# A change to a kernel

A Trainium2 kernel in raw Bass. Each change is traced through the code before it is run; then its result is given, and at the end why.

## The inputs

From the reference program:

~~~python
kernel_name = 'mk_flamingo_gated_d1_seqx_r4_4389c5'
~~~

The reference program's inputs, by name, type and shape:

~~~text
x: float32 [8, 256, 256]
ctx_1024: float32 [8, 256, 256]
mask_BxS2_bf1: bool [8, 256]
mask_BxSxS2_bf1: bool [8, 256, 256]
g_xattn: float32 [1]
g_ffn: float32 [1]
L0_xattn_Wq: float32 [256, 256]
L0_xattn_Wk: float32 [256, 256]
L0_xattn_Wv: float32 [256, 256]
L0_xattn_Wo: float32 [256, 256]
L0_xattn_bo: float32 [256]
L0_ffn_clip_x: float32 [1]
L0_ffn_clip_down: float32 [1]
L0_ffn_w_gate: float32 [704, 256]
L0_ffn_w_up: float32 [704, 256]
L0_ffn_w_down: float32 [256, 704]
~~~

## The kernel

This version passes the check below. Parts that the changes do not touch are left out, as marked.

~~~python
from contextlib import ExitStack
import concourse.bass as bass
from concourse import mybir
P = 128
ALU = mybir.AluOpType
ACT = mybir.ActivationFunctionType
AX = mybir.AxisListType
F32 = mybir.dt.float32
BF16 = mybir.dt.bfloat16
U8 = mybir.dt.uint8
MAGIC = 12582912.0
QMAX = 127.0
MASKED = 1e30
EPS = 1e-5
class Chain:
    def __init__(self, engine, sem):
        self.engine, self.sem, self.base, self.n = engine, sem, 0, 0
    def then(self, instruction):
        instruction.then_inc(self.sem, 1)
        self.n += 1
        return self.base + self.n
    def wait(self):
        self.engine.wait_ge(self.sem, self.base + self.n)
    def step(self, instruction):
        self.then(instruction)
        self.wait()
    def loop(self, i, per_iteration):
        self.before = self.base + self.n
        self.per = per_iteration
        self.base, self.n = self.before + i * per_iteration, 0
    def end(self, iterations):
        assert self.n == self.per, (self.n, self.per)
        self.base, self.n = self.before + iterations * self.per, 0
def flamingo_block(nc, x, ctx_in, mask_rows, mask_full, g_xattn, g_ffn, Wq, Wk, Wv, Wo, bo,
                   clip_x, clip_down, w_gate, w_up, w_down, out):
    B, S, E = x.shape
    I = w_gate.shape[0]
    H = 16
    D = E // H
    EC = E // P
    QC = S // P
    NT = B * QC
    T = B * S
    IC = -(-I // P)
    ILAST = I - (IC - 1) * P
    GROUPS = H // 4
    TERM_GROUPS = ((0, 3, 0), (3, 2, 1), (5, 1, 2))
    HI, MID, LO = (0, 2), (1, 1), (2, 0)
    KR = 6 * D
    KM = KR + 2
    HH = H // 2
    NB = S // 32
    NCH = 4
    CW = T // NCH
    CT = CW // P
    ONTO = 5
    AHEAD = 2
    PE_AT = {"max_tr": 1, ("pv", 1): H + 1, ("out", 1): 2 * H + 3, "next_max_tr": 9, ("pv", 0): 9,
             ("out", 0): H + 11}
    DVE_AT = {("row_max", 0): 3 * H + 12, ("turn", 1): H + 4, ("rec", 1): H + 5, ("scale", 1): H + 5, ("back", 1): H + 6,
              ("stats", 0): 2 * H + 12, ("stats", 1): 2 * H + 12, ("turn", 0): 12,
              ("rec", 0): 13, ("means", 0): 2 * H + 13, ("scale", 0): 13, ("back", 0): 14}
    ACT_AT = {"max": 1, ("scaled", 1): 2 * H + 3, "next_max": 9, ("scaled", 0): H + 11}
    PE_LAST = {"max_tr": 1, ("pv", 1): H + 1, ("out", 1): 2 * H + 2, ("out", 0): H + 6, ("out", 2): H + 7, ("pv", 0): 9}
    ACT_LAST = {"max": 1, ("scaled", 1): 2 * H + 2, ("scaled", 0): H + 6, ("scaled", 2): H + 7}
    RING, LAST = ([slot for h in range(H) for slot in (("exp", h), *(what for what, at in places.items() if at % H == h
                                                                   and what[0] != "pv"))]
                  for places in (PE_AT, PE_LAST))
    RING += [None] * (-len(RING) % 3)
    POOL_CHUNKS, DVE_CHUNKS = (1, 4), (0, 2, 3, 5)
    SCALE = float(D) ** -0.5
    assert E == 2 * P and S == 2 * P and D == 16 and CW == 512
    scratch = nc.dram_tensor("qk_parts", (B, 10, E, S), BF16).ap()
    x_dram = x.rearrange("b (c p) e -> p (b c) e", p=P)
    ctx_dram = ctx_in.rearrange("b (c p) e -> p (b c) e", p=P)
    out_dram = out.rearrange("b (c p) e -> p (b c) e", p=P)
    with ExitStack() as stack:
        def sb(name, shape, dt=F32):
            return stack.enter_context(nc.sbuf_tensor(name, shape, dt))
        def pb(name, shape, dt=F32):
            return stack.enter_context(nc.psum_tensor(name, shape, dt))
        def sem(name):
            return stack.enter_context(nc.semaphore(name))
# ... lines 84 to 103 left out
        max_parts = sb("max_parts", [HH, 2, 2, S], BF16)
        rec = sb("rec", [P, 2, NB])
        stats1 = sb("stats1", [P, 2, QC, 6])
        mv1 = sb("mv1", [P, 2, QC, 2])
# ... lines 108 to 114 left out
        row_max = sb("row_max", [P, NT])
# ... lines 116 to 139 left out
        used = [0]
        def part(size, first=False):
            used[0] = size if first else used[0] + size
            assert used[0] <= 8192
            return arena[:, used[0] - size:used[0]]
# ... lines 145 to 149 left out
        resid = sb("resid", [P, 2, 2, EC * S])
        turned = part(2 * S, True).rearrange("p (g j r) -> p g j r", g=2, j=NB)
        att = part(S).rearrange("p (j g d) -> p j g d", j=NB, g=2)
        att_t = part(2 * EC * S).rearrange("p (a c s) -> p a c s", a=2, c=EC)
        out_scaled = part(QC * E).rearrange("p (c e) -> p c e", c=QC)
# ... lines 155 to 180 left out
        gate_ready, carrier = sem("gate_ready"), sem("carrier")
        all_ready, full_counted, full_ready = sem("all_ready"), sem("full_counted"), sem("full_ready")
        stats_done, rstd_done, xn_ready = sem("stats_done"), sem("rstd_done"), sem("xn_ready")
        xt_done, ct_done = sem("xt_done"), sem("ct_done")
        xn_t_ready, ctx_t_ready = sem("xn_t_ready"), sem("ctx_t_ready")
        q_done, k_done, v_done = sem("q_done"), sem("k_done"), sem("v_done")
        hi_done, mid_done, lo_done = sem("hi_done"), sem("mid_done"), sem("lo_done")
        res_done = sem("res_done")
        v_stored = sem("v_stored")
        w_scaled, w_rounded, w_whole = sem("w_scaled"), sem("w_rounded"), sem("w_whole")
        wq_tr, wq_ready = sem("wq_tr"), sem("wq_ready")
        diag_ready, diag_done, wd_scale_ready = sem("diag_ready"), sem("diag_done"), sem("wd_scale_ready")
        a_done, max_done = sem("a_done"), sem("max_done")
        mt_done, mf_done, mp_done = sem("mt_done"), sem("mf_done"), sem("mp_done")
        s_done, exp_done = sem("s_done"), sem("exp_done")
        v_ready = sem("v_ready")
        pv_done, turn_done = sem("pv_done"), sem("turn_done")
        at_done = sem("at_done")
        wo_done, x_res_ready, x2_done = sem("wo_done"), sem("x_res_ready"), sem("x2_done")
        out_scaled_done = sem("out_scaled_done")
        means_done, hat_done = sem("means_done"), sem("hat_done")
        row_done = sem("row_done")
        rs2_ready, amax_part, amax_spread, scale_ready = (
            sem("rs2_ready"), sem("amax_part"), sem("amax_spread"), sem("scale_ready"))
        poison_sum, x_over_scale, last_hat = sem("poison_sum"), sem("x_over_scale"), sem("last_hat")
        xq_ready, xq_tr, xq_t_ready = sem("xq_ready"), sem("xq_tr"), sem("xq_t_ready")
        pool_h_done, up_copied, pool_x = sem("pool_h_done"), sem("up_copied"), sem("pool_x")
        gate_done, up_done, silu_done, h_done = sem("gate_done"), sem("up_done"), sem("silu_done"), sem("h_done")
        pad_zero, h_scale_ready = sem("pad_zero"), sem("h_scale_ready")
        y_rounded, y_free, hq_ready = sem("y_rounded"), sem("y_free"), sem("hq_ready")
        down_done, y_scaled, x2_stored = sem("down_done"), sem("y_scaled"), sem("x2_stored")
        out_last, summed, row_sum, stored_act = sem("out_last"), sem("summed"), sem("row_sum"), sem("stored_act")
        dve_chain, pool_chain = sem("dve_chain"), sem("pool_chain")
        G, CLIP, TG, EXPC, SIG = (scal[:, n:n + 2] for n in (0, 2, 4, 6, 8))
        AMAX, S_X, INV_X, HMAX, S_H, INV_H, OUT_S, PSUM_, PALL, TMP, TMP2 = (scal[:, n:n + 1] for n in range(10, 21))
        block = stack.enter_context(nc.Block())
        def tiles(b):
            return slice(QC * b, QC * b + QC) if isinstance(b, int) else bass.ds(b * QC, QC)
        def tile(t):
            return slice(t, t + 1) if isinstance(t, int) else bass.ds(t, 1)
        def probabilities(h):
            return p_first[:, h] if h < HH else p_second[:, h - HH]
        def ring_of(b):
            return LAST if isinstance(b, int) and b == B - 1 else RING
        def ring_bank(b, what):
            return bank_a[:, ring_of(b).index(what) % 3]
        def ring_free(b, what, known):
            ring = ring_of(b)
            i = ring.index(what)
            while True:
# ... lines 231 to 234 left out
                if known < 0:
                    return (mf_done, 1) if i % 3 == 2 else None
                before = ring[i]
                if before == "max_tr":
# ... lines 239 to 245 left out
        def at_head(places, h, b, p, known=B, ahead=True):
            return [(what, b - at // H if at >= H else b, (p, 1 - p)[at // H % 2]) for what, at in places.items()
                    if at % H == h and at // H <= known and (ahead or "next" not in what)]
        def w_load(queue, n, w):
            queue.dma_start(w_rows[:, n], w.rearrange("(c p) e -> p c e", p=P)).then_inc(w_in[n], 16)
        def ctx_load(queue, b):
            if b >= 2:
                queue.wait_ge(ct_done, b - 1)
            queue.dma_start(ctx_rows[:, b % 2], ctx_dram[:, tiles(b)]).then_inc(c_in[b % 2], 16)
        def product_free(n, c):
            if c in POOL_CHUNKS:
                return pool_h_done, 2 * n + (c // 3 + 1)
            return h_done, 4 * n + (DVE_CHUNKS.index(c) + 1)
        def hats(n):
            return v_all[:, n * CT:(n + 1) * CT].rearrange("p t e -> p (t e)")
        def alone(engine):
            engine.sem_inc(carrier, 1)
        def pairs(engine, first, last, step):
            with engine.Fori(0, (last - first + 1) // 2) as i:
                step(i * 2 + first, first % 2, i)
                step(i * 2 + (first + 1), 1 - first % 2, i)
        @block.sync
        def _(sp):
            def x_load(b):
                if b >= 2:
                    sp.wait_ge(x_in[b % 2], 16 * (b // 2))
                sp.dma_start(x_rows[:, tiles(b)], x_dram[:, tiles(b)]).then_inc(x_in[b % 2], 16)
# ... lines 273 to 295 left out
            def stack_load(b, p, quarter):
                h = slice(4 * quarter, 4 * quarter + 4)
                for at, n, k in TERM_GROUPS:
                    pair = scratch[tile(b), 0:2 * (3 + k)].rearrange("a (w k) (d h) s -> (a k d) w h s", w=2, h=H)
                    sp.dma_start(qk_st[at * D:(at + n) * D, :, p, h], pair[0:n * D, :, h]
                                 ).then_inc(stack_in[p][quarter], 16)
            def max_rows(b, p, half):
                sp.wait_ge(mp_done, 2 * b + half + 1)
                for k in range(2):
                    sp.dma_start(q_st[KR + k:KR + k + 1, p, HH * half:HH * half + HH],
                                 max_parts[:, half, k]).then_inc(max_in[half], 16)
# ... lines 307 to 321 left out
            def step(b, p, i=None, ahead=True, after=True):
                max_rows(b, p, 1)
                if isinstance(b, int) and b < 2:
                    sp.wait_ge(parts_out[p], 16 + 16 * B // 2)
                for quarter in range(4):
                    if quarter == 2 and ahead:
                        max_rows(b + 1, 1 - p, 0)
                    if after:
                        sp.wait_ge(s_done, H * b + 4 * quarter + 4)
                        stack_load(b + 2, p, quarter)
# ... lines 332 to 349 left out
        def _(pool):
# ... lines 351 to 362 left out
            def rstd(y, var, v, t, out):
                alone(pool)
                chain.step(pool.tensor_scalar(v, var, EPS, None, ALU.add))
                chain.step(pool.tensor_tensor(y, v, minus_half[:], ALU.pow))
                chain.step(pool.tensor_tensor(t, v, y, ALU.mult))
                chain.step(pool.tensor_tensor(v, t, y, ALU.mult))
                alone(pool)
                chain.step(pool.tensor_scalar(t, v, -0.5, 1.5, ALU.mult, ALU.add))
                alone(pool)
                return pool.tensor_tensor(out, y, t, ALU.mult)
            def project_rstd(b, p, i=None):
                pool.wait_ge(stats_done, b + 1)
                rstd(rs1[:, p], mv1[:, p, :, 1], newton[:, 0], newton[:, 1], rs1[:, p]).then_inc(rstd_done, 1)
            def lo_parts(b, p):
                for w in range(2):
                    pool.wait_ge(mid_done, 2 * b + w + 1)
                    pool.tensor_tensor(parts[:, p, w, LO[w]], resid[:, p, w], parts[:, p, w, MID[w]],
                                       ALU.subtract).then_inc(lo_done, 1)
            def project(b, p, i=None):
                project_rstd(b + 3, 1 - p)
                lo_parts(b, p)
# ... lines 384 to 396 left out
            for f in range(EC):
                for k in range(EC):
                    cols = slice(k * P, (k + 1) * P)
                    done = pool.tensor_copy(w_rows[:, 0, f, cols].rearrange("p (n g d) -> p n g d", n=4, g=2),
                                            w_rows[:, 3, f, cols].rearrange("p (g n d) -> p n g d", g=2, n=4))
            done.then_inc(wo_ordered, 1)
            def v_copy(b, p):
                alone(pool)
                pool.tensor_copy(v_cur[:, p, :, :, 0:D],
                                 v_all[:, tiles(b)].rearrange("p c (h d) -> p c h d", h=H)).then_inc(v_ready, 1)
            def max_split(b, half):
                pool.wait_ge(mf_done, 2 * b + half + 1)
                alone(pool)
                chain.step(pool.tensor_copy(max_parts[:, half, 0], max_f[:, half]))
                pool.tensor_tensor(max_parts[:, half, 1], max_f[:, half], max_parts[:, half, 0],
                                   ALU.subtract).then_inc(mp_done, 1)
            def second_rstd(b, p):
                pool.wait_ge(means_done, b + 1)
                alone(pool)
                rstd(newton[:, 2], mv2_now[:, p, :, 1], newton[:, 0], newton[:, 1], rs2[:, tiles(b)]).then_inc(rs2_ready, 1)
            def hat(b, p):
                pool.wait_ge(v_ready, b + 1)
                chain.step(pool.tensor_scalar(minus_mean[:], mv2_now[:, p, :, 0], -1.0, 0.0, ALU.mult, ALU.add))
                pool.wait_ge(rs2_ready, b + 2)
                for c in range(QC):
                    t = tile(b * QC + c)
                    done = pool.tensor_scalar(v_all[:, t].squeeze(1), x_rows[:, t].squeeze(1), minus_mean[:, c:c + 1],
                                              rs2[:, t], ALU.add, ALU.mult)
                done.then_inc(hat_done, 1)
            def residual(b, c):
                pool.wait_ge(x_res_ready, b + 1)
                pool.wait_ge(out_scaled_done, QC * b + c + 1)
                t = tile(b * QC + c)
                pool.tensor_tensor(x_rows[:, t].squeeze(1), x_rows[:, t].squeeze(1), out_scaled[:, c], ALU.add
                                   ).then_inc(x2_done, 1)
            def add_bias(b):
                pool.tensor_tensor(x_rows[:, tiles(b)], x_rows[:, tiles(b)],
                                   tg_bo[:].unsqueeze(1).to_broadcast([P, QC, E]), ALU.add
                                   ).then_inc(x_res_ready, 1)
            def step(b, p):
                if b:
                    pool.wait_ge(max_in[1], 32 * b)
                max_split(b, 1)
                add_bias(b)
                if b:
                    pool.wait_ge(pv_done, GROUPS * b)
                v_copy(b + 1, 1 - p)
                if b >= 2:
                    residual(b - 2, 1)
                pool.wait_ge(max_in[0], 32 * (b + 1))
                max_split(b + 1, 0)
                if b:
                    residual(b - 1, 0)
                if b >= 2:
                    second_rstd(b - 2, p)
                    hat(b - 2, p)
            project(4, 0)
            lo_parts(5, 1)
            pool.wait_ge(v_stored, 2)
            pool.wait_ge(consts, 1)
            v_copy(0, 0)
            lo_parts(6, 0)
            max_split(0, 0)
            lo_parts(7, 1)
            pool.wait_ge(tg_ready, 1)
            pool.wait_ge(v_stored, B + 1)
            for b in range(B - 1):
                step(b, b % 2)
            pool.wait_ge(max_in[1], 32 * (B - 1))
            max_split(B - 1, 1)
            add_bias(B - 1)
            residual(B - 3, 1)
# ... lines 469 to 479 left out
            def over_scale(n):
                pool.tensor_scalar(xq[:, n % 2].rearrange("p t e -> p (t e)"), hats(n), INV_X, MAGIC, ALU.mult, ALU.add
                                   ).then_inc(pool_x, 1)
            pool.wait_ge(scale_ready, 1)
# ... lines 484 to 486 left out
            for n in range(NCH):
                for m, c in enumerate(POOL_CHUNKS):
                    pool.wait_ge(silu_done, n * IC + c + 4)
                    pool.wait_ge(up_copied, 2 * n + m + 1)
                    pool.tensor_tensor(h_all[:, c, n * CW:(n + 1) * CW], up_scaled[:], silu[:, 1], ALU.mult
                                       ).then_inc(pool_h_done, 1)
                    if n == 0 and m == 0:
# ... lines 494 to 504 left out
        def _(act):
# ... lines 506 to 510 left out
            def weight_copy(n):
                act.wait_ge(w_tr, n + 1)
                src = spare[n % 2][:].rearrange("p (c f) -> p c f", c=EC)
                if n < 2:
                    for c in range(EC):
                        done = act.activation(w_t[:, n, c].rearrange("p (d h) -> p d h", d=D),
                                              src[:, c].rearrange("p (h d) -> p d h", d=D), ACT.Copy)
                else:
                    done = act.activation(w_t[:, n], src, ACT.Copy)
                done.then_inc(w_ready, 1)
            def xt_copy(b, p):
                act.wait_ge(xt_done, b + 1)
                act.activation(xn_t[:, p], bank_b[:, p], ACT.Copy).then_inc(xn_t_ready, 1)
# ... lines 524 to 548 left out
            act.wait_ge(consts, 3)
            def max_copy(b, half, start=False):
                act.wait_ge(mt_done, 2 * b + half + 1)
                if not start:
                    act.wait_ge(mp_done, 2 * b + half - 1)
                src = bank_m if start and not half else ring_bank(b - 1 + half, "max_tr" if half else "next_max_tr")
                act.activation(max_f[:, half], src[0:HH, 0:S], ACT.Copy).then_inc(mf_done, 1)
# ... lines 556 to 558 left out
            def round_weights(first, last):
                if last > first:
                    act.wait_ge(w_scaled, 1)
                for rows, n, r in weight_pieces[first:last]:
                    act.activation(rows, rows, ACT.Identity, scale=w_inv[0:r, n:n + 1], bias=magic[0:r]
                                   ).then_inc(w_rounded, 1)
            def mask_biases(b):
                act.wait_ge(mask_in, 16)
                t = bass.ds(b * (2 * QC), 2 * QC)
                act.activation(mask_bias[:, t], mask_u8[:, t], ACT.Identity, scale=MASKED, bias=minus_masked[:]
                               ).then_inc(mask_ready, 1)
            def project_and_mask(b, p, j):
                project(b, p, j)
                mask_biases(b)
            pairs(act, 0, 3, project_and_mask)
            act.wait_ge(small_in, 80)
            act.activation(TG, G, ACT.Tanh).then_inc(tanhs, 1)
            act.activation(EXPC, CLIP, ACT.Exp, scale=-1.0).then_inc(tanhs, 1)
            project(4, 0, 2)
            act.wait_ge(ffn_w_in, 80)
# ... lines 579 to 582 left out
            def exp(b, h):
                act.wait_ge(s_done, H * b + h + 1)
                if b:
                    act.wait_ge(pv_done, GROUPS * (b - 1) + h // 4 + 1)
                act.activation(probabilities(h), ring_bank(b, ("exp", h)).rearrange("p (c s) -> p c s", c=QC), ACT.Exp,
                               scale=SCALE).then_inc(exp_done, 1)
            def scaled_out(b, c, bank):
                act.wait_ge(wo_done, QC * b + c + 1)
                if b:
                    act.wait_ge(x2_done, QC * (b - 1) + c + 1)
                t = b * QC + c
                act.activation(out_scaled[:, c], bank[:, 0:E], ACT.Copy, scale=gate_x[:, t:t + 1]
                               ).then_inc(out_scaled_done, 1)
            def ffn_weights(n):
# ... lines 597 to 609 left out
                else:
                    act.activation(wd_t[0:ILAST, IC - 1], bank[0:ILAST, 0:E], ACT.Copy).then_inc(wq_ready, 1)
            def other(what, b, of, start=False):
                if what == "max":
                    max_copy(b, 1, start)
                elif what == "next_max":
                    max_copy(b + 1, 0)
                else:
                    scaled_out(of, min(what[1], 1), ring_bank(b, ("out", what[1])))
            def step(b, p, ahead=True):
                if b == 0:
                    act.wait_ge(parts_out[0], 16 + 16 * B // 2)
                for h in range(H):
                    exp(b, h)
                    for what, of, _ in at_head(ACT_AT if ahead else ACT_LAST, h, b, p, b, ahead):
                        other(what, b, of, b == 0)
                    if h == 3 and 1 <= b < 7:
                        round_weights(b + 7, b + 8)
                    if not ahead and h >= 11:
                        ffn_weights(h - 11)
# ... lines 630 to 643 left out
            def first_xq_copy(half):
                act.wait_ge(xq_tr, half + 1)
                cols = slice(half * 2 * P, (half + 1) * 2 * P)
                act.activation(xq_t[:, :, cols], spare[half][:].bitcast(BF16).rearrange("p (k t) -> p k t", k=EC)[:, :, cols],
                               ACT.Copy).then_inc(xq_t_ready, 1)
            def xq_copy(n):
                act.wait_ge(xq_tr, n + 2)
                act.activation(xq_t[:, :, bass.ds(n * CW, CW)],
                               bank_m[:].bitcast(BF16).rearrange("p (k t) -> p k t", k=EC), ACT.Copy
                               ).then_inc(xq_t_ready, 1)
            def silus(n, copy=True):
                for c in range(IC):
# ... lines 656 to 659 left out
                    act.activation(silu[0:r, c % 3], bank_b[0:r, c % 3], ACT.Silu,
                                   scale=w_scale_x[0:r, c:c + 1]).then_inc(silu_done, 1)
                    if c in POOL_CHUNKS:
                        act.wait_ge(up_done, u + 1)
# ... lines 664 to 675 left out
            with act.Fori(0, NCH) as n:
                for q in range(CT):
                    t = n * CT + q
                    act.wait_ge(y_free, t + 1)
                    act.activation(h_round[:, q], h_all[:, :, bass.ds(t * P, P)], ACT.Identity,
                                   scale=INV_H, bias=magic[:]).then_inc(y_rounded, 1)
            act.wait_ge(out_last, 2)
            act.dma_start(out_dram[:, T // P - 1], x_rows[:, T // P - 1]).then_inc(stored_act, 16)
            act.wait_ge(stored_act, 16)
        @block.vector
        def _(dve):
# ... lines 687 to 693 left out
            def stats(b, p, j):
                dve.wait_ge(x_in[p], j * 16 + 16)
                alone(dve)
                for c in range(QC):
                    chain.then(dve.bn_stats(stats1[:, p, c], x_rows[:, tile(b * QC + c)]))
                chain.wait()
                alone(dve)
                for c in range(QC):
                    done = dve.bn_aggr(mv1[:, p, c], stats1[:, p, c])
                done.then_inc(stats_done, 1)
            def normalise(b, p):
                dve.wait_ge(rstd_done, b + 1)
                for c in range(QC):
                    done = dve.tensor_scalar(xn[:, p, c], x_rows[:, tile(b * QC + c)].squeeze(1),
                                             mv1[:, p, c, 0:1], rs1[:, p, c:c + 1], ALU.subtract, ALU.mult)
                done.then_inc(xn_ready, 1)
            def ctx_copy(b, p):
                dve.wait_ge(ct_done, b + 1)
                dve.tensor_copy(ctx_t[:, p], bank_b[:, 2 + p]).then_inc(ctx_t_ready, 1)
            def maxima(b, p, h, bank):
                dve.wait_ge(a_done, H * b + h + 1)
                dve.tensor_reduce(neg_max[:, p, :, h], bank.rearrange("p (c s) -> p c s", c=QC),
                                  axis=AX.X, op=ALU.max, negate=True).then_inc(max_done, 1)
            def project(b, p, j, xs=True, st=True):
                if xs:
                    normalise(b + 2, p)
                if st:
                    stats(b + 3, 1 - p, j + 1 + p)
                for w in range(2):
                    dve.wait_ge(hi_done, 2 * b + w + 1)
                    dve.tensor_tensor(resid[:, p, w], bank_a[:, w], parts[:, p, w, HI[w]], ALU.subtract
                                      ).then_inc(res_done, 1)
                if xs:
                    ctx_copy(b + 2, p)
            def mask_sums(n):
                dve.wait_ge(mask_in, 16)
                t = bass.ds(n * (NT // 4), NT // 4)
                chain.then(dve.tensor_reduce(mask_sum[:, t], mask_u8[:, t], axis=AX.X, op=ALU.add))
            def weight_amax(g):
                dve.wait_ge(ffn_w_in, 80)
                chain.then(dve.tensor_reduce(w_amax[:, bass.ds(g * IC, IC - 1)], wgu_rows[:, tile(g), 0:IC - 1].squeeze(1),
                                             axis=AX.X, op=ALU.max, apply_absolute_value=True))
                chain.then(dve.tensor_reduce(w_amax[0:ILAST, bass.ds(g * IC + (IC - 1), 1)],
                                             wgu_rows[0:ILAST, tile(g), IC - 1].squeeze(1),
                                             axis=AX.X, op=ALU.max, apply_absolute_value=True))
# ... lines 739 to 756 left out
            dve.tensor_copy(pad_f[:], pad_u8[:]).then_inc(pad_ready, 1)
            chain.wait()
            dve.tensor_reduce(mask_all[:], mask_sum[:], axis=AX.X, op=ALU.min).then_inc(all_ready, 1)
            project(4, 0, 2)
            dve.wait_ge(full_counted, 1)
            chain.step(dve.tensor_tensor(poison[:], mask_sum[:], bank_m[:, 0:NT], ALU.min))
            dve.tensor_copy(full_rows[:], bank_m[:, NT:NT + 1]).then_inc(full_ready, 1)
            dve.wait_ge(tanhs, 2)
            dve.tensor_scalar(tg_bo[:], tg_bo[:], TG[:, 0:1], None, ALU.mult).then_inc(tg_ready, 1)
            chain.step(dve.tensor_scalar(EXPC, EXPC, 1.0, None, ALU.add))
            chain.then(dve.reciprocal(SIG, EXPC))
            chain.step(dve.reciprocal(poison[:], poison[:]))
            chain.step(dve.tensor_scalar(poison[:], poison[:], 0.0, None, ALU.mult))
            dve.tensor_reduce(PSUM_, poison[:], axis=AX.X, op=ALU.add).then_inc(poison_sum, 1)
            dve.tensor_scalar(gate_x[:], poison[:], TG[:, 0:1], None, ALU.add).then_inc(gate_ready, 1)
            chain.step(dve.tensor_reduce(w_amax[:, 2 * IC:], wd_rows[:], axis=AX.X, op=ALU.max, apply_absolute_value=True))
            chain.step(dve.tensor_scalar(w_scale[:], w_amax[:], 1.0 / QMAX, None, ALU.mult))
            dve.reciprocal(w_inv[:], w_scale[:]).then_inc(w_scaled, 1)
            project(5, 1, 2, st=False)
            def project_and_maxima(b, p, first):
                for w in range(2):
                    maxima(0, 0, first + 2 * w, bank_b[:, 2 * w])
                    maxima(0, 0, first + 2 * w + 1, bank_b[:, 2 * w + 1])
                    dve.wait_ge(hi_done, 2 * b + w + 1)
                    dve.tensor_tensor(resid[:, p, w], bank_a[:, w], parts[:, p, w, HI[w]], ALU.subtract
                                      ).then_inc(res_done, 1)
                for h in range(first + 4, first + HH):
                    maxima(0, 0, h, bank_b[:, h % 4])
            project_and_maxima(6, 0, 0)
            project_and_maxima(7, 1, HH)
            def turn(b, pair, g=slice(0, 2)):
                dve.wait_ge(pv_done, GROUPS * b + 2 * pair + g.stop)
                done = dve.transpose(turned[:, g].rearrange("p g j r -> p (g j r)"), bank_o[:, g.start * S:g.stop * S])
                done.then_inc(turn_done, 1)
            def reciprocals(b, pair, g=slice(0, 2), turns=1):
                dve.wait_ge(turn_done, 2 * b + pair + turns)
                chain.then(dve.reciprocal(rec[:, g], turned[:, g, :, D]))
            def scale_heads(g=slice(0, 2)):
                chain.wait()
                chain.then(dve.tensor_tensor(att[:, :, g].rearrange("p j g d -> p g j d"), turned[:, g, :, 0:D],
                                             rec[:, g].unsqueeze(3).to_broadcast([P, g.stop - g.start, NB, D]),
                                             ALU.mult))
            def back(b, p, pair):
                chain.wait()
                if pair == 0 and not (isinstance(b, int) and b < 2):
                    dve.wait_ge(wo_done, QC * (b - 1))
                dve.transpose(att_t[:, p, pair], att[:].rearrange("p j g d -> p (j g d)")).then_inc(at_done, 1)
            def residual(b):
                dve.wait_ge(x_res_ready, b + 1)
                for c in range(QC):
                    t = b * QC + c
                    dve.wait_ge(wo_done, QC * b + c + 1)
                    dve.scalar_tensor_tensor(x_rows[:, t], bank_b[:, 2 + c, 0:E], gate_x[:, t:t + 1],
                                             x_rows[:, t], ALU.mult, ALU.add).then_inc(x2_done, 1)
            def row_stats(b, c):
                dve.wait_ge(x2_done, QC * (b + 1))
                alone(dve)
                chain.then(dve.bn_stats(stats2[:, c], x_rows[:, tile(b * QC + c)]))
            def row_means(b, p):
                chain.wait()
                if not (isinstance(b, int) and b == 0):
                    dve.wait_ge(hat_done, b)
                alone(dve)
                for c in range(QC):
                    done = dve.bn_aggr(mv2_now[:, p, c], stats2[:, c])
                done.then_inc(means_done, 1)
            def row_maxima(b):
                dve.wait_ge(hat_done, b + 2)
                dve.tensor_reduce(row_max[:, tiles(b)], v_all[:, tiles(b)], axis=AX.X, op=ALU.max,
                                  apply_absolute_value=True).then_inc(row_done, 1)
            def last_row_maxima():
                dve.wait_ge(means_done, B)
                dve.wait_ge(v_ready, B)
                for c in range(QC):
                    chain.then(dve.tensor_scalar(v_all[:, (B - 1) * QC + c], x_rows[:, (B - 1) * QC + c],
                                                 mv2_now[:, 1, c, 0:1], None, ALU.subtract))
                chain.wait()
                dve.tensor_reduce(row_max[:, tiles(B - 1)], v_all[:, tiles(B - 1)], axis=AX.X, op=ALU.max, apply_absolute_value=True
                                  ).then_inc(row_done, 1)
            def whole_weights(u):
                ranges = ((wgu_b[:, 0, 0:IC - 1], wgu_rows[:, 0, 0:IC - 1]), (wgu_b[:, 1, 0:IC - 1], wgu_rows[:, 1, 0:IC - 1]),
                          (wgu_b[0:ILAST, :, IC - 1], wgu_rows[0:ILAST, :, IC - 1]), (wd_b[:], wd_rows[:]))
                if u == 0:
                    dve.wait_ge(w_rounded, 2 * IC + EC)
                if u < 3:
                    for whole, rounded in ranges[u:u + 1] if u < 2 else ranges[2:]:
                        chain.then(dve.tensor_scalar(whole, rounded, -MAGIC, None, ALU.add))
                if u == 3:
                    chain.wait()
                    for whole, _ in ranges:
                        done = dve.tensor_scalar(whole, whole, QMAX, -QMAX - 1, ALU.min, ALU.max)
                    done.then_inc(w_whole, 1)
                if u == 4:
                    for c in range(EC):
                        done = dve.tensor_scalar(wd_diag[:, c], ident_f[:], w_scale[:, 2 * IC + c:2 * IC + c + 1],
                                                 None, ALU.mult)
                    done.then_inc(diag_ready, 1)
            def other(what, b, p):
                if what[0] == "row_max":
                    row_maxima(b)
                elif what[0] == "means":
                    row_means(b, p)
                elif what[0] == "stats":
                    row_stats(b, what[1])
                elif what[0] == "turn":
                    turn(b, what[1])
                elif what[0] == "rec":
                    reciprocals(b, what[1])
                elif what[0] == "scale":
                    scale_heads()
                else:
                    back(b, p, what[1])
            def step(b, p, known=B):
                for h in range(H):
                    for what, of, q in at_head(DVE_AT, h, b, p, known):
                        other(what, of, q)
                    maxima(b + 1, 1 - p, h, bank_b[:, h % 4])
            def groups(b, pair, g=slice(0, 2), turns=1):
                turn(b, pair, g)
                reciprocals(b, pair, g, turns)
                scale_heads(g)
            def statistics(b):
                row_stats(b, 0)
                row_stats(b, 1)
                row_means(b, b % 2)
            def last_step():
                whole_weights(0)
                groups(B - 2, 1)
                back(B - 2, 0, 1)
                whole_weights(1)
                whole_weights(2)
                statistics(B - 3)
                whole_weights(3)
                row_maxima(B - 4)
                groups(B - 1, 0)
                back(B - 1, 1, 0)
                statistics(B - 2)
                whole_weights(4)
                row_maxima(B - 3)
                groups(B - 1, 1, slice(0, 1))
                groups(B - 1, 1, slice(1, 2), 2)
                back(B - 1, 1, 1)
                row_maxima(B - 2)
                residual(B - 1)
                statistics(B - 1)
            for b in range(B - 1):
                step(b, b % 2, b)
            last_step()
            last_row_maxima()
            dve.wait_ge(diag_done, 1)
            chain.step(dve.tensor_reduce(PALL, bank_o[:, E:E + P], axis=AX.X, op=ALU.add))
            chain.then(dve.tensor_tensor(SIG[:, 0:1], SIG[:, 0:1], PALL, ALU.add))
            dve.tensor_copy(wd_scale[:], bank_o[:, 0:E]).then_inc(wd_scale_ready, 1)
            dve.wait_ge(rs2_ready, B + 1)
            dve.wait_ge(row_done, B)
            last = slice((B - 1) * QC, B * QC)
            chain.step(dve.tensor_tensor(row_max[:, last], row_max[:, last], rs2[:, last], ALU.mult))
            dve.tensor_reduce(TMP, row_max[:], axis=AX.X, op=ALU.max).then_inc(amax_part, 1)
            dve.wait_ge(amax_spread, 1)
            chain.step(dve.tensor_reduce(AMAX, bank_m[:, 0:P], axis=AX.X, op=ALU.max))
            chain.step(dve.tensor_scalar(S_X, AMAX, SIG[:, 0:1], 1.0 / QMAX, ALU.mult, ALU.mult))
            dve.reciprocal(INV_X, S_X).then_inc(scale_ready, 1)
            dve.wait_ge(scale_ready, 1)
            def quantise(n, a):
                dve.wait_ge(xq_tr, n + 1)
                if isinstance(n, int):
                    chain.wait()
                else:
                    dve.wait_ge(pool_x, n - 1)
                chain.then(dve.tensor_scalar(xq_b[:], xq[:, tile(a)].squeeze(1), -MAGIC, QMAX, ALU.add, ALU.min))
            def clip(t=slice(0, CT)):
                chain.wait()
                dve.tensor_scalar(xq_b[:, t], xq_b[:, t], -QMAX - 1, None, ALU.max).then_inc(xq_ready, 1)
            chain.step(dve.tensor_scalar(xq[:, 0, 0:2], v_all[:, 0:2], INV_X, MAGIC, ALU.mult, ALU.add))
            chain.then(dve.tensor_scalar(xq_b[:, 0:2], xq[:, 0, 0:2], -MAGIC, QMAX, ALU.add, ALU.min))
            clip(slice(0, 2))
            dve.wait_ge(x_over_scale, 1)
            chain.then(dve.tensor_scalar(xq_b[:, 2:4], xq[:, 0, 2:4], -MAGIC, QMAX, ALU.add, ALU.min))
            chain.then(dve.tensor_scalar(w_scale_x[:], w_scale[:, 0:2 * IC], S_X, None, ALU.mult))
            clip(slice(2, 4))
            chain.then(dve.tensor_scalar(xq[:, 1].rearrange("p t e -> p (t e)"), hats(1), INV_X, MAGIC, ALU.mult, ALU.add))
            quantise(1, 1)
            clip()
            dve.wait_ge(pad_zero, 2)
            up_banks = (bank_b[:, 3], bank_a[:, 0], bank_a[:, 1])
            def h_maximum(n, c):
                r, u = (P if c < IC - 1 else ILAST), n * IC + c
                if c in POOL_CHUNKS:
                    dve.wait_ge(pool_h_done, 2 * n + c // 3 + 2)
                else:
                    dve.wait_ge(h_done, 4 * n + DVE_CHUNKS.index(c) + 3)
                chain.then(dve.tensor_reduce(h_max[0:r, tile(u)], h_all[0:r, c, bass.ds(n * CW, CW)], axis=AX.X, op=ALU.max,
                                             apply_absolute_value=True))
            def products(n, ahead=False):
                for c, maxima_of in zip(DVE_CHUNKS, ((), (0,), (2, 1), (3,))):
                    r, u = (P if c < IC - 1 else ILAST), n * IC + c
                    dve.wait_ge(up_done, u + 1)
                    dve.wait_ge(silu_done, u + 4)
                    dve.scalar_tensor_tensor(h_all[0:r, c, bass.ds(n * CW, CW)], up_banks[c % 3][0:r],
                                             w_scale_x[0:r, IC + c:IC + c + 1], silu[0:r, c % 3],
                                             ALU.mult, ALU.mult).then_inc(h_done, 1)
                    for m in maxima_of:
                        h_maximum(n, m)
# ... lines 960 to 970 left out
            products(3)
            chain.wait()
            dve.tensor_reduce(TMP2, h_max[:], axis=AX.X, op=ALU.max).then_inc(amax_part, 1)
            dve.wait_ge(amax_spread, 2)
            chain.step(dve.tensor_reduce(HMAX, bank_m[:, 0:P], axis=AX.X, op=ALU.max))
            chain.step(dve.tensor_scalar(S_H, HMAX, SIG[:, 1:2], 1.0 / QMAX, ALU.mult, ALU.mult))
            dve.reciprocal(INV_H, S_H).then_inc(h_scale_ready, 1)
            chain.step(dve.tensor_scalar(OUT_S, S_H, TG[:, 1:2], None, ALU.mult))
            chain.then(dve.tensor_scalar(wd_scale[:], wd_scale[:], OUT_S, None, ALU.mult))
            def whole(b):
                def round_tile(i):
                    dve.wait_ge(y_rounded, i + 1)
                    dve.tensor_scalar(hq[:, :, i * P:(i + 1) * P], h_round[:, i % CT], -MAGIC, None, ALU.add
                                      ).then_inc(y_free, 1)
                def clip_tile(i):
                    t = slice(i * P, (i + 1) * P)
                    dve.wait_ge(y_free, i + CT + 1)
                    dve.tensor_scalar(hq[:, :, t], hq[:, :, t], QMAX, -QMAX - 1, ALU.min, ALU.max
                                      ).then_inc(hq_ready, 1)
# ... lines 990 to 997 left out
            def scale_down(b):
                if b == 0:
                    chain.wait()
                dve.wait_ge(down_done, b + 1)
                dve.tensor_tensor(v_all[:, tiles(b)], bank_b[:, b % 4].rearrange("p (c e) -> p c e", c=QC),
                                  wd_scale[:].unsqueeze(1).to_broadcast([P, QC, E]), ALU.mult
                                  ).then_inc(y_scaled, 1)
# ... lines 1005 to 1014 left out
        def _(pe):
            mm, tr = nc.tensor.matmul, nc.tensor.transpose
            pe.wait_ge(idents, 4)
            def weight_tr(n):
                if n < 3:
                    pe.wait_ge(w_in[n], 16)
                else:
                    pe.wait_ge(wo_ordered, 1)
                rows = w_rows[:, n % 3]
                for k in range(EC):
                    for f in range(EC):
                        done = tr(spare[n % 2][:, k * E + f * P:k * E + (f + 1) * P],
                                  rows[:, f, k * P:(k + 1) * P], ident_f[:])
                done.then_inc(w_tr, 1)
# ... lines 1029 to 1041 left out
            def max_tr(b, p, half, to, used):
                if used:
                    pe.wait_ge(*used)
                pe.wait_ge(max_done, H * b + HH * (half + 1))
                for c in range(QC):
                    done = tr(to[0:HH, c * P:(c + 1) * P], neg_max[:, p, c, HH * half:HH * (half + 1)], ident_f[:])
                done.then_inc(mt_done, 1)
# ... lines 1049 to 1103 left out
            def project_and_scores(b, p, j, first, masked):
                def scores(n):
                    early_scores(first + n, masked)
                    if first and n == 1:
                        max_tr(0, 0, 0, bank_m, (w_ready, 4))
                project(b, p, j, ahead=False, between=scores)
                for n in range(6, HH):
                    scores(n)
# ... lines 1112 to 1134 left out
            def attend(masked):
                def scores_for_max(b, p, j, h):
                    if h % 4 == 0:
                        pe.wait_ge(stack_in[p][h // 4], 48 * j + 48)
                    pe.wait_ge(max_done, H * b + h - 3)
                    for c in range(QC):
                        to = bank_b[:, h % 4, c * S:(c + 1) * S]
                        done = mm(to, q_st[0:KR, p, h, c * P:(c + 1) * P], k_st[0:KR, p, h], start=True,
                                  stop=not masked)
                        if masked:
                            done = mm(to, ident_b[:], mask_bias[:, tile(b * QC + c)].squeeze(1), start=False, stop=True)
                    done.then_inc(a_done, 1)
                def scores_for_exp(b, p, h, known):
# ... lines 1148 to 1160 left out
                    done.then_inc(s_done, 1)
                def product_with_v(b, p, g, start=False):
                    if g == 0:
                        pe.wait_ge(v_ready, b + 1)
                    pe.wait_ge(exp_done, H * b + 4 * g + 4)
                    if g % 2 == 0 and not start:
                        pe.wait_ge(turn_done, 2 * b + g // 2)
                    for k in range(QC):
                        for n in range(4):
                            h = 4 * g + n
                            done = mm(bank_o[n * 2 * D:(n + 1) * 2 * D, g % 2 * S:(g % 2 + 1) * S], v_cur[:, p, k, h],
                                      probabilities(h)[:, k], start=(k == 0), stop=(k == QC - 1))
                    done.then_inc(pv_done, 1)
                def project_out(b, p, c, to, used):
                    if used:
                        pe.wait_ge(*used)
                    pe.wait_ge(at_done, 2 * b + 2)
                    for f in range(EC):
                        done = mm(to[:, 0:E], att_t[:, p, f, c * P:(c + 1) * P], w_t[:, 3, f],
                                  start=(f == 0), stop=(f == EC - 1))
                    done.then_inc(wo_done, 1)
                def other(what, b, p, of, q, known):
                    if what == "max_tr":
                        max_tr(b, p, 1, ring_bank(b, what), ring_free(b, what, known))
                    elif what == "next_max_tr":
                        max_tr(b + 1, 1 - p, 0, ring_bank(b, what), ring_free(b, what, known))
                    elif what[0] == "out":
                        project_out(of, q, min(what[1], 1), ring_bank(b, what), ring_free(b, what, known))
                    else:
                        for g in range(2 * what[1], 2 * what[1] + 2):
                            product_with_v(of, q, g, known == 0 and g == 0)
                def step(b, p, j, known=2 * B, ahead=True, after=True):
                    for h in range(H):
                        scores_for_exp(b, p, h, known)
                        if h + AHEAD < H:
                            if ahead:
                                scores_for_max(b + 1, 1 - p, j + p, h + AHEAD)
                        elif after:
                            scores_for_max(b + 2, p, j + 1, h + AHEAD - H)
                        for what, of, q in at_head(PE_AT if ahead else PE_LAST, h, b, p, known, ahead):
                            other(what, b, p, of, q, known)
                        if not ahead and h == H - 2:
                            product_with_v(b, p, 2)
                        if not ahead and h >= 11:
                            ffn_weights(h - 11)
# ... lines 1206 to 1223 left out
                for f in range(EC):
                    pe.wait_ge(at_done, 2 * B - 1 + f)
                    for c in range(QC):
                        done = mm(bank_b[:, 2 + c, 0:E], att_t[:, 1, f, c * P:(c + 1) * P], w_t[:, 3, f],
# ... lines 1228 to 1240 left out
            def spread(to, column):
                return tr(to, column.to_broadcast([P, P]), ident_f[:])
# ... lines 1243 to 1250 left out
            def xq_transpose(n):
                pe.wait_ge(xq_ready, n + 2)
                bank = bank_m[:].bitcast(BF16)
                for k in range(EC):
                    for t in range(CT):
                        done = tr(bank[:, k * CW + t * P:k * CW + (t + 1) * P], xq_b[:, t, k * P:(k + 1) * P],
                                  ident_b[:])
                done.then_inc(xq_tr, 1)
            def first_xq_transpose(half):
                pe.wait_ge(xq_ready, half + 1)
                bank = spare[half][:].bitcast(BF16)
                for k in range(EC):
                    for t in range(2 * half, 2 * half + 2):
                        done = tr(bank[:, k * CW + t * P:k * CW + (t + 1) * P], xq_b[:, t, k * P:(k + 1) * P],
                                  ident_b[:])
                done.then_inc(xq_tr, 1)
# ... lines 1267 to 1289 left out
            def down(n, p, i=None):
                for q in range(2):
                    b = n * 2 + q
                    pe.wait_ge(y_scaled, b + 1)
                    for c in range(QC):
                        pe.wait_ge(hq_ready, b * QC + c + 1)
                        for f in range(IC):
                            last = mm(bank_b[:, 2 * p + q, c * E:(c + 1) * E],
                                      hq[:, f, bass.ds(b * S + c * P, P)], wd_t[:, f],
                                      start=(f == 0), stop=(f == IC - 1))
                    last.then_inc(down_done, 1)
            pe.wait_ge(pad_zero, 2)
            pairs(pe, 0, 3, down)
_INS = ['x', 'ctx_1024', 'mask_BxS2_bf1', 'mask_BxSxS2_bf1', 'g_xattn', 'g_ffn', 'L0_xattn_Wq', 'L0_xattn_Wk',
        'L0_xattn_Wv', 'L0_xattn_Wo', 'L0_xattn_bo', 'L0_ffn_clip_x', 'L0_ffn_clip_down', 'L0_ffn_w_gate',
        'L0_ffn_w_up', 'L0_ffn_w_down']
def kernel(**inputs):
# ... lines 1307 to 1312 left out
    for name in _INS:
# ... lines 1314 to 1317 left out
        args.append(nc.dram_tensor(f"in_{name}", a.shape, _mybir.dt.from_np(a.dtype), kind="ExternalInput").ap())
    shape = inputs['x'].shape
    out = nc.dram_tensor("out_0", shape, _mybir.dt.float32, kind="ExternalOutput").ap()
# ... lines 1321 to 1324 left out
~~~

## The check

Each version is built for the chip and then run in the instruction-level simulator with its race detector on. The run must end, and the outputs must be finite and agree with the reference within bounds. A version can fail by a data race, a semaphore race, a deadlock, NaN or inf, wrong values, a read of memory that it has not written, or a refusal by the build. The simulator fills memory that was never written with NaN and refuses most reads of bytes that still belong to an earlier tile.

## Change 1, to the kernel above

~~~diff
--- before.py
+++ after.py
@@ -57,9 +57,9 @@
     AHEAD = 2
     PE_AT = {"max_tr": 1, ("pv", 1): H + 1, ("out", 1): 2 * H + 3, "next_max_tr": 9, ("pv", 0): 9,
              ("out", 0): H + 11}
-    DVE_AT = {("row_max", 0): 3 * H + 12, ("turn", 1): H + 4, ("rec", 1): H + 5, ("scale", 1): H + 5, ("back", 1): H + 6,
+    DVE_AT = {("row_max", 0): 3 * H + 12, ("turn", 1): H + 4, ("rec", 1): H + 5, ("back", 1): H + 11,
               ("stats", 0): 2 * H + 12, ("stats", 1): 2 * H + 12, ("turn", 0): 12,
-              ("rec", 0): 13, ("means", 0): 2 * H + 13, ("scale", 0): 13, ("back", 0): 14}
+              ("rec", 0): 13, ("means", 0): 2 * H + 13, ("back", 0): H + 3}
     ACT_AT = {"max": 1, ("scaled", 1): 2 * H + 3, "next_max": 9, ("scaled", 0): H + 11}
     PE_LAST = {"max_tr": 1, ("pv", 1): H + 1, ("out", 1): 2 * H + 2, ("out", 0): H + 6, ("out", 2): H + 7, ("pv", 0): 9}
     ACT_LAST = {"max": 1, ("scaled", 1): 2 * H + 2, ("scaled", 0): H + 6, ("scaled", 2): H + 7}
@@ -196,6 +196,7 @@
         v_ready = sem("v_ready")
         pv_done, turn_done = sem("pv_done"), sem("turn_done")
         at_done = sem("at_done")
+        rec_done, scaled_done = sem("rec_done"), sem("scaled_done")
         wo_done, x_res_ready, x2_done = sem("wo_done"), sem("x_res_ready"), sem("x2_done")
         out_scaled_done = sem("out_scaled_done")
         means_done, hat_done = sem("means_done"), sem("hat_done")
@@ -429,6 +430,12 @@
                 t = tile(b * QC + c)
                 pool.tensor_tensor(x_rows[:, t].squeeze(1), x_rows[:, t].squeeze(1), out_scaled[:, c], ALU.add
                                    ).then_inc(x2_done, 1)
+            def scale_heads(b, pair):
+                pool.wait_ge(rec_done, 2 * b + pair + 1)
+                if 2 * b + pair:
+                    pool.wait_ge(at_done, 2 * b + pair)
+                pool.tensor_tensor(att[:].rearrange("p j g d -> p g j d"), turned[:, :, :, 0:D],
+                                   rec[:].unsqueeze(3).to_broadcast([P, 2, NB, D]), ALU.mult).then_inc(scaled_done, 1)
             def add_bias(b):
                 pool.tensor_tensor(x_rows[:, tiles(b)], x_rows[:, tiles(b)],
                                    tg_bo[:].unsqueeze(1).to_broadcast([P, QC, E]), ALU.add
@@ -443,10 +450,13 @@
                 v_copy(b + 1, 1 - p)
                 if b >= 2:
                     residual(b - 2, 1)
+                if b:
+                    scale_heads(b - 1, 1)
                 pool.wait_ge(max_in[0], 32 * (b + 1))
                 max_split(b + 1, 0)
                 if b:
                     residual(b - 1, 0)
+                scale_heads(b, 0)
                 if b >= 2:
                     second_rstd(b - 2, p)
                     hat(b - 2, p)
@@ -786,18 +796,26 @@
             project_and_maxima(7, 1, HH)
             def turn(b, pair, g=slice(0, 2)):
                 dve.wait_ge(pv_done, GROUPS * b + 2 * pair + g.stop)
+                if 2 * b + pair:
+                    dve.wait_ge(scaled_done, min(2 * b + pair, 2 * B - 3))
                 done = dve.transpose(turned[:, g].rearrange("p g j r -> p (g j r)"), bank_o[:, g.start * S:g.stop * S])
                 done.then_inc(turn_done, 1)
-            def reciprocals(b, pair, g=slice(0, 2), turns=1):
+            def reciprocals(b, pair, g=slice(0, 2), turns=1, own=False):
                 dve.wait_ge(turn_done, 2 * b + pair + turns)
-                chain.then(dve.reciprocal(rec[:, g], turned[:, g, :, D]))
+                if not own:
+                    dve.reciprocal(rec[:, g], turned[:, g, :, D]).then_inc(rec_done, 1)
+                else:
+                    chain.then(dve.reciprocal(rec[:, g], turned[:, g, :, D]))
             def scale_heads(g=slice(0, 2)):
                 chain.wait()
                 chain.then(dve.tensor_tensor(att[:, :, g].rearrange("p j g d -> p g j d"), turned[:, g, :, 0:D],
                                              rec[:, g].unsqueeze(3).to_broadcast([P, g.stop - g.start, NB, D]),
                                              ALU.mult))
-            def back(b, p, pair):
-                chain.wait()
+            def back(b, p, pair, own=False):
+                if own:
+                    chain.wait()
+                else:
+                    dve.wait_ge(scaled_done, 2 * b + pair + 1)
                 if pair == 0 and not (isinstance(b, int) and b < 2):
                     dve.wait_ge(wo_done, QC * (b - 1))
                 dve.transpose(att_t[:, p, pair], att[:].rearrange("p j g d -> p (j g d)")).then_inc(at_done, 1)
@@ -862,8 +880,6 @@
                     turn(b, what[1])
                 elif what[0] == "rec":
                     reciprocals(b, what[1])
-                elif what[0] == "scale":
-                    scale_heads()
                 else:
                     back(b, p, what[1])
             def step(b, p, known=B):
@@ -873,7 +889,7 @@
                     maxima(b + 1, 1 - p, h, bank_b[:, h % 4])
             def groups(b, pair, g=slice(0, 2), turns=1):
                 turn(b, pair, g)
-                reciprocals(b, pair, g, turns)
+                reciprocals(b, pair, g, turns, own=True)
                 scale_heads(g)
             def statistics(b):
                 row_stats(b, 0)
@@ -882,20 +898,20 @@
             def last_step():
                 whole_weights(0)
                 groups(B - 2, 1)
-                back(B - 2, 0, 1)
+                back(B - 2, 0, 1, own=True)
                 whole_weights(1)
                 whole_weights(2)
                 statistics(B - 3)
                 whole_weights(3)
                 row_maxima(B - 4)
                 groups(B - 1, 0)
-                back(B - 1, 1, 0)
+                back(B - 1, 1, 0, own=True)
                 statistics(B - 2)
                 whole_weights(4)
                 row_maxima(B - 3)
                 groups(B - 1, 1, slice(0, 1))
                 groups(B - 1, 1, slice(1, 2), 2)
-                back(B - 1, 1, 1)
+                back(B - 1, 1, 1, own=True)
                 row_maxima(B - 2)
                 residual(B - 1)
                 statistics(B - 1)
~~~

### Trace

1. The hunks, in order.
- `DVE_AT`: both `scale` entries go. `("back", 1)` moves from H+6 to H+11, `("back", 0)` from 14 to H+3.
- New semaphores `rec_done` and `scaled_done`.
- Pool gains `scale_heads(b, pair)`: reads `turned` and `rec`, writes `att`, waits on `rec_done` and `at_done`, increments `scaled_done`.
- Pool `step`: calls `scale_heads(b - 1, 1)` and `scale_heads(b, 0)`.
- DVE `turn`: waits on `scaled_done`. `reciprocals` increments `rec_done` unless `own`. `back` waits on `scaled_done` unless `own`.
- DVE `other` loses `scale`. `groups` and the three `back` calls in `last_step` use `own=True`.

2. Constants. `CW == 512`, `NCH = 4` and `CW = T // NCH` give T = 2048. S = 2P = 256, so B = 8. H = 16, QC = 2, EC = 2, GROUPS = 4.

3. New Pool operands. `att`, `turned` and `rec` are SBUF, in arena slices or `sb("rec", [P, 2, NB])`. The Trainium skill's GPSIMD page forbids PSUM operands, and none is used here. Views are [P, 2, 8, 16] on all sides. The Pool instruction works partition by partition, and the previous `att` writer is awaited through `at_done`. This is legal.

4. Counts in the steady loop. DVE runs `for b in range(B - 1): step(b, b % 2, b)`, steps 0 to 6. `at_head` keeps an entry only when `at // H <= known`, and gives it to block b - at // H.
- Step 0: h=12 `turn(0,0)`; h=13 `reciprocals(0,0)`, making `rec_done` 1. No `back`, as both are now at H or more.
- Step 1: h=3 `back(0,0)`; h=4 `turn(0,1)`; h=5 `reciprocals(0,1)`, making 2; h=11 `back(0,1)`; h=12 `turn(1,0)`; h=13 makes 3.
- Step 6: h=3 `back(5,0)`; h=4 and 5 pair (5,1); h=11 `back(5,1)`; h=12 `turn(6,0)`; h=13 `rec_done` 13.

Pool also runs steps 0 to 6: `scale_heads(b,0)` 7 times and `scale_heads(b-1,1)` 6 times, so `scaled_done` ends at 13. That equals the cap `2 * B - 3`.

5. Could Pool read `turned` or `rec` while DVE rewrites them? `turn` waits for `scaled_done` of 2b + pair, which Pool's multiply posts on completion. For `turn(0,1)` that is 1, from `scale_heads(0,0)`. The reciprocal comes after that turn on DVE, behind `dve.wait_ge(turn_done, ...)`, so the old `rec` has been read too. In the other direction, `pool.wait_ge(rec_done, 2 * b + pair + 1)` follows a reciprocal that itself waited for the transpose. Both directions are ordered.

6. Is `att` rewritten before it is turned back? `scale_heads(b, pair)` waits for `at_done` of 2b + pair. For (0,1) that is 1, from `back(0,0)` at step 1 h=3; for (6,0) it is 12. The steady loop gives `at_done` 6 × 2 = 12 by step 6 h=11, so `scale_heads(6,0)` runs and posts `scaled_done` 13. Within the loop the ordering holds.

7. Could the middle steps jam? Take step 3.
- DVE h=3 runs `back(2,0)`, needing `scaled_done` 5 from Pool step 2. Ahead of it Pool has `residual(1,0)`, fed by PE's `("out", 0)` at step 2 h=11. That PE product needs `at_done` 4, which `back(1,1)` posts at DVE step 2 h=11.
- For that, `scale_heads(1,1)` in Pool step 2 stands behind `pv_done` 8 (PE h=1), `residual(0,1)` (PE out at h=3) and `rec_done` 4 (DVE h=5). All precede h=11.
- DVE's `maxima` at h=11 reads scores that PE issued at h=9, since `AHEAD = 2`, so PE waiting at h=11 does not block DVE from reaching `back`.
- `back(2,0)` also waits for `wo_done` 2, from `project_out(0, ...)`, finished by step 2 h=3.

The middle trips advance.

8. The last trip: who turns back pair (6,0)? `("back", 0)` at H + 3 = 19 gives block b - 1, so `back(6,0)` would belong to step 7. `range(B - 1)` stops at step 6. Previously, at 14, it fell in step 6 itself. `last_step` then begins:

`whole_weights(0)`, `groups(B - 2, 1)`, `back(B - 2, 0, 1, own=True)`.

No call in it is `back(B - 2, 0, 0)`. Its three calls are (6,1), (7,0) and (7,1). So `back(6,0)` is issued nowhere, and `groups(6,1)` overwrites `att` once `scaled_done` is 13. `att_t[:, 0, 0]` would keep block 4's data.

9. What the missing increment does. `at_done` is 12 after the loop and 13 after `back(6,0,1)`. On PE, the last block uses `PE_LAST`, where `("out", 0): H + 6` falls at h=6 of step 7 with `of` = 6. `project_out` there does `pe.wait_ge(at_done, 2 * b + 2)`, which is 14.

Can DVE supply the 14th? Its next `back` is (7,0), behind `groups(B - 1, 0)`, whose `turn` waits for `pv_done` of 4·7 + 0 + 2 = 30. Those products are `("pv", 0): 9` in `PE_LAST`, issued by PE at h=9, after the h=6 wait. PE waits at h=6 for DVE; DVE waits for PE's h=9. That closes a cycle.

Parts of `attend` are left out, including the call for the last block, but its printed `step` with `ahead` false fixes this order. Even were the cycle avoided, printed `pe.wait_ge(at_done, 2 * B - 1 + f)` asks for 16 at f = 1, and only 15 increments exist.

10. Could a race come before it? In `last_step`, `turn(6,1)` waits for `scaled_done` min(13, 13) = 13, so Pool has finished reading `turned` and `rec` and writing `att`. The own-engine chain orders reciprocal, multiply and transpose through `chain.wait()`. `back(6,0,1)` writes only `att_t[:, 0, 1]`, last used by block 4; PE's `out` products of block 4 end in step 6 at h=3. `back(5,0)` waited for `wo_done` 8, and `back(5,1)` at h=11 depends through `scale_heads(5,1)` and `residual(4,1)` on block 4's second product. No earlier fault appears.

11. Weighing. The handshakes with Pool close, but the shift of `("back", 0)` by one step lacks its tail instance. The stale `att_t` block is a wrong-value fault that is never consumed, because the wait for `at_done` 14 stops PE first, on every schedule. The forecast is a hang in the last block.

Verdict before the run: it deadlocks (chance of passing: 2 in 100).

### Result

The version deadlocked.

~~~text
DeadlockException: Deadlock detected!
simulate(): machine quiescent with 18 timeline(s) still parked — deadlock:
  Core 0: DVE waits for PE, PE waits for DVE.
  The program has branches, so an instruction said to be still to come may never run.
  Core 0: DVE is stuck at I-2527 (EventSemaphore, just before kernel.py:801): pv_done (Sem171) is 28 and must be >= 30. PE I-4220 (Matmult, kernel.py:1187) would add 1, but comes 20 instructions after I-4194, where PE is stuck; 27 more instructions would add to it.
  Core 0: PE is stuck at I-4194 (Matmult, kernel.py:1195): at_done (Sem173) is 13 and must be >= 14. DVE I-2535 (StreamTranspose, kernel.py:821) would add 1, but comes 5 instructions after I-2527, where DVE is stuck; 1 more instruction would add to it.
  Core 0: PL is stuck at I-854 (TensorTensor, kernel.py:431): out_scaled_done (Sem179) is 12 and must be >= 13. ACT I-1586 (Activation, kernel.py:604) would add 1, but comes 1 instruction after I-1585, where ACT is stuck; 1 more instruction would add to it.
  Core 0: SP is stuck at I-33
~~~

## Trying a fix

Steps 8 and 9 found this fault. In the message, PE at I-4194 holds `at_done` at 13 of 14, and DVE at I-2527 holds `pv_done` at 28 of 30. The repair must issue the missing `back(B - 2, 0, 0)` before `groups(B - 2, 1)` overwrites `att`.

~~~diff
--- before.py
+++ after.py
@@ -898,4 +898,5 @@
             def last_step():
                 whole_weights(0)
+                back(B - 2, 0, 0)
                 groups(B - 2, 1)
                 back(B - 2, 0, 1, own=True)
~~~

The added call waits for `scaled_done` 13, which Pool's step 6 supplies, and for `wo_done` 10, reached by PE's step 6 at h=3. It then makes `at_done` 13, so pair (6,1) makes 14 and the last block ends at 16. Pool's last wait on `at_done` is only 12. The wait for `turn_done` in `groups(B - 2, 1)`, on a transpose issued after the added `back`, keeps `att` safe from the next multiply. A remaining risk is a Pool hazard in the left-out tail that the hang hid. Chance of passing: 91 in 100.

The patched version passed the check.

The run confirms that block 6's missing transpose was all that the check still lacked, left-out Pool tail included; the patched version was not run on a chip. The patch cures the fault: `att_t` gets its missing half and the count its increment. No part of the change is given up. The added call's wait for `scaled_done` 13 is one that the `turn` in `groups(B - 2, 1)` already had. A `("back", 0)` offset of 15 would also issue it, untested.

## Why change 1 failed

The rule, from the code and the message, is that a semaphore wait passes only once enough increments have arrived. Before the change the offset 14 lay below `H`, so each DVE step turned back pair 0 of its own block and `range(B - 1)` reached them all but the last block's. At `H + 3` the same loop stops one block sooner, and `last_step` had no call for block 6's pair 0. A chip would hang too: the Trainium skill's hang page names unsatisfiable waits as a cause (not run).

The trace in hindsight. The forecast was right, by the right cause. Steps 8 and 9 decided it, and they hold. Step 9 leaned partly on the left-out last call in `attend`; the message's stuck pair settles that. Step 7's claim that the middle trips advance is confirmed: the message's counts stand in the last block. The patched version's `back(B - 2, 0, 0)` also raises the total to 16, which removes the shortfall that step 9 noted at `2 * B - 1 + f`.

To carry over. When a table offset in a software-pipelined loop moves an action into a later trip, check that the tail code issues the instances that the shortened loop no longer reaches, by counting its semaphore to the end against the last waits.
